# GNN attention prologue: count cast and degree sum shared between ScalarE and VectorE, first head's preparation issued ahead of the range-flag branch

A Trainium2 kernel in raw Bass, reviewed for correctness before it was run.

## The reference

~~~python
import numpy as np
import jax
import jax.numpy as jnp
def _softmax(x, axis=-1):
    return jax.nn.softmax(x, axis=axis)
def _gelu(x):
    return jax.nn.gelu(x, approximate=True)
def _silu(x):
    return jax.nn.silu(x)
def _sigmoid(x):
    return jax.nn.sigmoid(x)
def _layernorm(x, axis=-1, eps=1e-05):
    m = jnp.mean(x, axis=axis, keepdims=True)
    v = jnp.var(x, axis=axis, keepdims=True)
    return (x - m) / jnp.sqrt(v + eps)
def _scatter_add(tgt, idx, src, axis=0):
    return tgt.at[idx].add(src)
def _segment_sum(src, seg, n):
    return jax.ops.segment_sum(src, seg, n)
kernel_name = 'mk_gnn_ffn_d1_gnn_r8_0b0455'
def setup_inputs(seed: int=0):
    np.random.seed(seed)
    _w = jnp.asarray
    def _rec_inputs():
        import jax
        import jax.numpy as jnp
        _gk = jax.random.key(seed)
        x = -0.0001394 + 0.9999 * jax.random.normal(jax.random.fold_in(_gk, 1), (1250, 768), jnp.float32)
        src = jax.random.randint(jax.random.fold_in(_gk, 2), (20000,), 0, 1250, jnp.int32)
        dst = jnp.minimum((1250 * jax.random.uniform(jax.random.fold_in(_gk, 3), (20000,)) ** 2.0).astype(jnp.int32), 9999)
        _o = jnp.argsort(dst, stable=True)
        src = src[_o]
        dst = dst[_o]
        return (x, src, dst)
    x, src, dst = _rec_inputs()
    def _L0_gnn_setup():
        import jax, jax.numpy as jnp
        import numpy as np
        N = 6250
        E = 31250
        H = 12
        D = 64
        NEG_SLOPE = 0.2
        key = jax.random.key(seed)
        k1, k2, k3, k4, k5, k6, k7 = jax.random.split(key, 7)
        h = jax.random.normal(k1, (N, H * D), dtype=jnp.float32)
        src = jnp.concatenate([jnp.arange(N, dtype=jnp.int32), jax.random.randint(k2, (E - N,), 0, N, dtype=jnp.int32)])
        dst = jnp.concatenate([jnp.arange(N, dtype=jnp.int32), jax.random.randint(k3, (E - N,), 0, N, dtype=jnp.int32)])
        xav = 1.414 / np.sqrt(D)
        W_fc = jax.random.normal(k4, (D, D), dtype=jnp.float32) * xav
        attn_l = jax.random.normal(k5, (H, D), dtype=jnp.float32) * 0.15
        attn_r = jax.random.normal(k6, (H, D), dtype=jnp.float32) * 0.15
        W_res = jax.random.normal(k7, (D, D), dtype=jnp.float32) * xav
        return {'h': h, 'W_fc': W_fc, 'attn_l': attn_l, 'attn_r': attn_r, 'W_res': W_res, 'src': src, 'dst': dst}
    _L0_gnn_all = _L0_gnn_setup()
    _L0_gnn_in = {k: v for k, v in _L0_gnn_all.items() if k in ('W_fc', 'attn_l', 'attn_r', 'W_res')}
    del _L0_gnn_all
    def _L0_ffn_setup():
        import jax, jax.numpy as jnp
        import numpy as np
        E, TOPK = (32, 2)
        D, HID, BOT, OUT = (768, 256, 256, 768)
        B, S = (2, 128)
        key = jax.random.key(seed)
        ks = jax.random.split(key, 7)
        p = lambda k, shape: jax.random.normal(k, shape, dtype=jnp.float32) * 0.02
        return {'x': jax.random.normal(ks[0], (B, S, D), dtype=jnp.float32), 'gate_w': p(ks[1], (E, D)), 'W1': p(ks[2], (E, D, HID)), 'b1': jnp.zeros((E, HID), jnp.float32), 'W2': p(ks[3], (E, HID, HID)), 'b2': jnp.zeros((E, HID), jnp.float32), 'W3': p(ks[4], (E, HID, BOT)), 'b3': jnp.zeros((E, BOT), jnp.float32), 'Wl': p(ks[5], (E, BOT, OUT)), 'bl': jnp.zeros((E, OUT), jnp.float32)}
    _L0_ffn_all = _L0_ffn_setup()
    _L0_ffn_in = {k: v for k, v in _L0_ffn_all.items() if k in ('gate_w', 'W1', 'b1', 'W2', 'b2', 'W3', 'b3', 'Wl', 'bl')}
    del _L0_ffn_all
    return {'x': x, 'src': src, 'dst': dst, 'L0_gnn_W_fc': _L0_gnn_in['W_fc'], 'L0_gnn_attn_l': _L0_gnn_in['attn_l'], 'L0_gnn_attn_r': _L0_gnn_in['attn_r'], 'L0_gnn_W_res': _L0_gnn_in['W_res'], 'L0_ffn_gate_w': _L0_ffn_in['gate_w'], 'L0_ffn_W1': _L0_ffn_in['W1'], 'L0_ffn_b1': _L0_ffn_in['b1'], 'L0_ffn_W2': _L0_ffn_in['W2'], 'L0_ffn_b2': _L0_ffn_in['b2'], 'L0_ffn_W3': _L0_ffn_in['W3'], 'L0_ffn_b3': _L0_ffn_in['b3'], 'L0_ffn_Wl': _L0_ffn_in['Wl'], 'L0_ffn_bl': _L0_ffn_in['bl']}
def reference(x, src, dst, L0_gnn_W_fc, L0_gnn_attn_l, L0_gnn_attn_r, L0_gnn_W_res, L0_ffn_gate_w, L0_ffn_W1, L0_ffn_b1, L0_ffn_W2, L0_ffn_b2, L0_ffn_W3, L0_ffn_b3, L0_ffn_Wl, L0_ffn_bl):
    import jax
    import jax.numpy as jnp
    def _L0_gnn_ref(h, W_fc, attn_l, attn_r, W_res, src, dst):
        import jax, jax.numpy as jnp
        import numpy as np
        N = 6250
        E = 31250
        H = 12
        D = 64
        NEG_SLOPE = 0.2
        n = h.shape[0]
        hh = h.reshape(n, H, D)
        ft = jnp.einsum('nhd,ed->nhe', hh, W_fc)
        a1 = jnp.einsum('nhd,hd->nh', ft, attn_l)
        a2 = jnp.einsum('nhd,hd->nh', ft, attn_r)
        e = jax.nn.leaky_relu(a1[src] + a2[dst], negative_slope=NEG_SLOPE)
        m = jax.ops.segment_max(e, dst, num_segments=n)
        ee = jnp.exp(e - m[dst])
        denom = jax.ops.segment_sum(ee, dst, num_segments=n)
        alpha = ee / denom[dst]
        agg = jax.ops.segment_sum(alpha[:, :, None] * ft[src], dst, num_segments=n)
        res = jnp.einsum('nhd,ed->nhe', hh, W_res)
        return jax.nn.relu((res + agg).reshape(n, H * D))
    def _L0_ffn_ref(x, gate_w, W1, b1, W2, b2, W3, b3, Wl, bl):
        import jax, jax.numpy as jnp
        import numpy as np
        E, TOPK = (32, 2)
        D, HID, BOT, OUT = (768, 256, 256, 768)
        B, S = (2, 128)
        Bz, Sl, d = x.shape
        xt = x.reshape(-1, d)
        scores = jax.nn.softmax(xt @ gate_w.T, axis=-1)
        topk_w, topk_idx = jax.lax.top_k(scores, TOPK)
        topk_w = topk_w / (topk_w.sum(-1, keepdims=True) + 1e-20)
        gelu = lambda v: jax.nn.gelu(v, approximate=False)
        h = gelu(jnp.einsum('nd,edh->enh', xt, W1) + b1[:, None, :])
        h = gelu(jnp.einsum('enh,ehg->eng', h, W2) + b2[:, None, :])
        z = jnp.einsum('eng,egb->enb', h, W3) + b3[:, None, :]
        out_all = jnp.einsum('enb,ebo->eno', z, Wl) + bl[:, None, :]
        sel = jnp.take_along_axis(out_all.transpose(1, 0, 2), topk_idx[:, :, None], axis=1)
        y = (sel * topk_w[:, :, None]).sum(axis=1)
        return y.reshape(Bz, Sl, OUT)
    x = x + _L0_gnn_ref(_layernorm(x, axis=-1), L0_gnn_W_fc, L0_gnn_attn_l, L0_gnn_attn_r, L0_gnn_W_res, src, dst)
    x = x + _L0_ffn_ref(_layernorm(x, axis=-1)[None], L0_ffn_gate_w, L0_ffn_W1, L0_ffn_b1, L0_ffn_W2, L0_ffn_b2, L0_ffn_W3, L0_ffn_b3, L0_ffn_Wl, L0_ffn_bl)[0]
    return x
_drawn_inputs = setup_inputs
def setup_inputs(seed=0):
    import zlib
    import numpy as np
    out = dict(_drawn_inputs(seed))
    spreads = {'L0_ffn_b1': (0.0, 0.8),
     'L0_ffn_b2': (0.0, 0.8),
     'L0_ffn_b3': (0.0, 0.509),
     'L0_ffn_bl': (0.0, 0.8)}
    factors = {'L0_ffn_W1': 8.0, 'L0_ffn_W2': 8.0, 'L0_ffn_W3': 8.0, 'L0_ffn_Wl': 3.492}
    for name, (base, spread) in spreads.items():
        noise = np.random.default_rng([zlib.crc32(name.encode()), seed]).standard_normal(out[name].shape)
        drawn = base * np.exp(spread * noise) if base else spread * noise
        out[name] = jnp.asarray(drawn.astype(out[name].dtype))
    for name, factor in factors.items():
        out[name] = (out[name] * factor).astype(out[name].dtype)
    return out
~~~

## The kernel before

This version passed the check below.

Parts that the change does not touch are left out, as marked.

~~~python
from contextlib import ExitStack
import concourse.bass as bass
from concourse import mybir
ALU = mybir.AluOpType
ACT = mybir.ActivationFunctionType
AX = mybir.AxisListType
F32 = mybir.dt.float32
BF16 = mybir.dt.bfloat16
F16 = mybir.dt.float16
I32 = mybir.dt.int32
U32 = mybir.dt.uint32
RMAX = bass.bass_isa.ReduceOp.max
P = 128
SLOPE = 0.2
LN_EPS = 1e-5
GSIZE = 2
WIN = 48
CRING = 8
WSTEP = CRING // GSIZE
WRING = 2
SRING = 4
NEG = 4
WSLOTS = 4
MAX_RANGE = 80.0
MAX_COUNT = 256.0
FAR = 8192.0
class Chain:
    def __init__(self, eng, sem):
        self.eng, self.sem, self.n = eng, sem, 0
    def link(self, ins):
        ins.then_inc(self.sem, 1)
        self.n = self.n + 1
        self.eng.wait_ge(self.sem, self.n)
def at_col(a, i):
    return a[:, i:i + 1] if isinstance(i, int) else a[:, bass.ds(i, 1)]
def at_mid(a, i):
    return a[:, i] if isinstance(i, int) else a[:, bass.ds(i, 1)].squeeze(1)
def run(eng, n, body, chain=None, links=0, first=False):
    n0 = chain.n if chain else 0
    if first:
        body(0, False)
    with eng.Fori(int(first), n - 1) as q:
        if chain:
            chain.n = n0 + q * links
# ... lines 45 to 48 left out
def gnn_moe_kernel(nc, x, src, dst, W_fc, attn_l, attn_r, W_res, gate_w,
                   W1, b1, W2, b2, W3, b3, Wl, bl, out, h2_dram, y_dram, res_dram):
    N, F = x.shape
    H, D = attn_l.shape
    E = src.shape[0]
    NX, _, HID = W1.shape
    NT = -(-N // P)
    NP = NT * P
    LAST = N - (NT - 1) * P
    C6 = F // P
    HC = HID // P
    ET = E // P
    EREM = E - ET * P
    ETP = 160
    ET1 = ETP - P
    NG = ETP // GSIZE
    CW = NP + WIN
    KW = NT * WIN
    D1 = D + 1
    ITS = [(0, NT // 2), (NT // 2, NT)]
    PART = NT // 2 * P
    MORE = -(-N // WIN)
    OT = 2 * N // P
    assert NT == 10 and F == 768 and H == 12 and D == 64 and NX == 32 and HID == 256
    with ExitStack() as ctx:
        def sb(name, shape, dt=F32):
            return ctx.enter_context(nc.sbuf_tensor(name, shape, dt))
        def sem(name):
            return ctx.enter_context(nc.semaphore(name))
        banks = [ctx.enter_context(nc.psum_tensor(f"bank{i}", [P, 512], F32)) for i in range(6)]
        duo = ctx.enter_context(nc.psum_tensor("duo", [P, 2, 512], F32))
        ft = sb("ft", [P, NT * H * D1])
        xp_mem = sb("xp_mem", [P, 2 * 1950 + 1300])
        c_mem = sb("c_mem", [P, NT * CW])
        cbf_mem = sb("cbf_mem", [P, NT * NP // 2])
        agg = sb("agg", [P, NT * H * D1])
        w_mem = sb("w_mem", [P, 16 * HID])
        ft4 = ft[:, :].rearrange("p (t h e) -> p t h e", t=NT, h=H)
        agg4 = agg[:, :].rearrange("p (t h e) -> p t h e", t=NT, h=H)
        xt = [agg[:, F * i:F * (i + 1)] for i in range(2)]
# ... lines 89 to 119 left out
        YR = 4
        ypair = [agg[:, 2 * F * i:2 * F * (i + 1)] for i in range(YR)]
        xres = [[xp_mem[:, F * (2 * k + i):F * (2 * k + i + 1)] for i in range(2)] for k in range(2)]
        def carve(mem, at_float, shape, dt=F32, parts=P):
            n = 1
            for d in shape:
# ... lines 126 to 269 left out
        MK = 8 + 5 * NG
        WH = 17
        W0, WT = 4, 6 + WH * H
        XS = 58
# ... lines 274 to 281 left out
        def _(sp):
# ... lines 283 to 338 left out
            load_expert(2, 2)
            with sp.Fori(1, NX // WSLOTS) as q:
                for s in range(WSLOTS):
                    sp.wait_ge(l4_done, q * WSLOTS + (s + 1 - WSLOTS))
                    load_expert(q * WSLOTS + s, s)
            sp.wait_ge(flag3_ready, 1)
            with sp.If(sp.value_load(flags[0:1, 2:3]) > 0):
                with sp.Fori(0, OT) as j:
                    sp.wait_ge(extra_step, j * XK + (X0 + 1))
                    e = sp.snap(sp.value_load(at_col(ov_exi[0:1, :], j)), min_val=0, max_val=NX - 1)
                    for tile, w in ((w1s, W1), (w2s, W2), (w3s, W3), (wls, Wl)):
                        sp.dma_start(tile[0].rearrange("p c m -> p (c m)"),
                                     w[bass.ds(e, 1), :, :].squeeze(0)
                                     .rearrange("(p c) m -> p (c m)", p=P)).then_inc(ex_in_w, 16)
                sp.wait_ge(extra_step, X0 + OT * XK + 1)
# ... lines 354 to 368 left out
        def _(pool):
            g = nc.gpsimd
            ch = Chain(pool, pool_chain)
            pool.sem_inc(xp_ready, 1)
            g.memset(edges[:, 2, :], 16000).then_inc(edges_zeroed, 1)
            g.memset(edges[:, 3, :], N - 1).then_inc(edges_zeroed, 1)
# ... lines 375 to 384 left out
            g.memset(c_mem[:, :], 0.0).then_inc(counts_zeroed, 1)
            ch.link(g.memset(ones_b[:, :], 1.0))
            ch.link(g.affine_select(out=before[:, :], in_=ones_b[:, :], compare_op=ALU.is_ge, fill=0.0,
                                    base=-1, pattern=[[1, P]], channel_multiplier=-1))
            for tile, pat in ((iota_x, [[1, NX]]),):
                ch.link(g.iota(tile[:, :], pattern=pat, base=0, channel_multiplier=0,
                               allow_small_or_imprecise_dtypes=True))
            ch.link(g.iota(pair_id[:, :], pattern=[[2 * P, NT], [1, 2]], base=1, channel_multiplier=2,
                           allow_small_or_imprecise_dtypes=True))
            ch.link(g.affine_select(out=valid[:, :], in_=ones_f[:, 0:1], compare_op=ALU.is_ge, fill=0.0,
                                    base=LAST - 1, pattern=[[0, 1]], channel_multiplier=-1))
            ch.link(g.memset(ft4[:, :, :, D:D1].rearrange("p t h e -> p (t h) e"), 1.0))
            pool.sem_inc(const2_ready, 1)
            pool.wait_ge(far_ready, 1)
            g.partition_all_reduce(far_all[:, :], far[:, :], P, RMAX).then_inc(far_all_ready, 1)
            pool.wait_ge(red_ready, 2)
            g.partition_all_reduce(allr[:, 0:2], red[:, 0:2], P, RMAX).then_inc(allr_ready, 1)
            pool.wait_ge(red_ready, 3)
            g.partition_all_reduce(allr[:, 2:3], red[:, 2:3], P, RMAX).then_inc(allr_ready, 1)
            pool.wait_ge(e_ready, 1)
            pool.wait_ge(ft_ready, 2 * NT)
            pool.wait_ge(flag2_ready, 1)
            with pool.If(pool.value_load(flags[0:1, 1:2]) < 1):
                with pool.Fori(0, H // 2) as hh:
                    for s in range(2):
                        h = hh * 2 + s
                        pool.wait_ge(xp_ready, h + 1)
                        for b in range(2):
                            g.tensor_tensor(x12[:, :, b, :], ft4[:, :, bass.ds(h, 1), :].squeeze(2),
                                            e12[:, b, :, bass.ds(h, 1)].broadcast_to([P, NT, D1]), ALU.mult)\
                                .then_inc(x_made, 1)
                        pool.wait_ge(hi_ready, h + 1)
                        g.tensor_tensor(x12, x12, xp[s][:, :, 0], ALU.subtract).then_inc(rest_made, 1)
                        pool.wait_ge(mid_ready, h + 1)
                        g.tensor_tensor(xp[s][:, :, 2], x12, xp[s][:, :, 1], ALU.subtract).then_inc(xp_ready, 1)
            pool.wait_ge(slots_ready, 1)
            for i in range(2):
                pool.wait_ge(h2_out[i], 16 * (NT // 2))
            pool.wait_ge(h2_turned, 2 + NT)
            for i in range(2):
                g.memset(xg[i], 0.0).then_inc(xg_zeroed, 1)
            pool.wait_ge(xg_zeroed, 2)
            token_bound = pool.to_reg(NP - 1)
            row_bound = pool.to_reg(2 * NP - 1)
            def gather(e, b):
                ch.link(g.tensor_copy(gi[b][:, :], at_col(slot_g, e)))
                pool.sem_inc(gathers_begun, 1)
                g.indirect_dma_start(xg[b], None, h2_dram, bass.IndirectOffsetOnAxis(gi[b][:, 0:1], 0),
                                     bounds_check=token_bound, oob_is_err=False).then_inc(xg_in[b], 16)
            def scatter(e, b):
                ch.link(g.tensor_copy(so[b][:, :], at_col(slot_s, e)))
                pool.wait_ge(ya_ready, e + 1)
                pool.wait_ge(yd_ready, e + 1)
                pool.sem_inc(scatters_begun, 1)
                g.indirect_dma_start(y_dram, bass.IndirectOffsetOnAxis(so[b][:, 0:1], 0), ys[b], None,
                                     bounds_check=row_bound, oob_is_err=False).then_inc(y_out[b], 16)
            gather(0, 0)
# ... lines 442 to 454 left out
            with pool.If(pool.value_load(flags[0:1, 2:3]) > 0):
                g.iota(iota_o, pattern=[[1, OT]], base=0, channel_multiplier=0,
                       allow_small_or_imprecise_dtypes=True).then_inc(extra_step, 1)
                pool.wait_ge(y_out[0], NX // 2 * 16)
                with pool.Fori(0, OT) as j:
                    pool.wait_ge(extra_step, j * XK + (X0 + 1))
                    g.tensor_copy(gi[0][:, :], at_col(ov_g, j)).then_inc(extra_step, 1)
# ... lines 462 to 464 left out
                    pool.sem_inc(gathers_begun, 1)
                    g.indirect_dma_start(xg[0], None, h2_dram, bass.IndirectOffsetOnAxis(gi[0][:, 0:1], 0),
                                         bounds_check=token_bound, oob_is_err=False).then_inc(ex_in_x, 16)
                    pool.wait_ge(extra_step, j * XK + (X0 + XK - 1))
                    pool.sem_inc(scatters_begun, 1)
                    g.indirect_dma_start(y_dram, bass.IndirectOffsetOnAxis(so[0][:, 0:1], 0), ys[0], None,
                                         bounds_check=row_bound, oob_is_err=False).then_inc(ex_out, 16)
                    pool.wait_ge(ex_out, j * 16 + 16)
                    pool.sem_inc(extra_step, 2)
        @block.vector
        def _(dve):
# ... lines 476 to 484 left out
            dve.wait_ge(edges_float, 2)
            v.tensor_reduce(tmin[:, 0:1], edges_f[:, 1, :], AX.X, ALU.min).then_inc(edges_float, 1)
            v.tensor_reduce(tmin[0:ET1, 1:2], edges_f[0:ET1, 3, :], AX.X, ALU.min).then_inc(edges_float, 1)
            dve.wait_ge(edges_turned, 1)
            link(v.tensor_copy(lo_row[0:1, :], banks[1][0:1, 0:ETP]))
# ... lines 490 to 503 left out
            link(v.scalar_tensor_tensor(key[:, :], jt_f[:, :], float(WIN), dd[:, :], ALU.mult, ALU.add))
            v.tensor_reduce(far[:, :], pen[:, :], AX.X, ALU.max).then_inc(far_ready, 1)
            v.tensor_tensor(key[:, :], key[:, :], pen[:, :], ALU.add).then_inc(key_ready, 1)
            dve.wait_ge(bd_turned, 1)
# ... lines 508 to 549 left out
            def norm(t, xin, hout, var_ready, sd_ready, done):
# ... lines 551 to 556 left out
                link(v.reciprocal(rstd[:, :], sd[:, :]))
                v.tensor_scalar(hout, xin, mv[:, 0:1], rstd[:, 0:1], ALU.subtract, ALU.mult).then_inc(done, 1)
            def norm1(t, s, q):
                dve.wait_ge(x_in[s], q * 16 + 16)
# ... lines 561 to 575 left out
            QT = ETP // CRING // NT
            assert QT == 2 and QT * NT * CRING == ETP
            for t in range(NT):
                with dve.Fori(QT * t, QT * t + 1) as q:
                    windows(q, False)
                if t >= 1:
# ... lines 582 to 584 left out
                if t < NT - 1:
                    with dve.Fori(QT * t + 1, QT * t + 2) as q:
                        windows(q, False)
                else:
# ... lines 589 to 594 left out
            with dve.If(dve.value_load(flags[0:1, 0:1]) > 0):
                with dve.Fori(0, MORE) as p_:
                    n = p_ * MK
                    for i, make in enumerate((
                            lambda: v.tensor_scalar(dd, dd, float(WIN), None, ALU.subtract),
                            lambda: v.tensor_scalar(lo_min[0:1, :], lo_min[0:1, :], float(WIN), float(N),
                                                    ALU.add, ALU.min),
# ... lines 602 to 608 left out
                        make().then_inc(more_step, 1)
                    with dve.Fori(0, NG) as gq:
                        m = n + gq * 5
                        dve.wait_ge(more_step, m + 9)
                        v.tensor_tensor(oha[:, 0:GSIZE, :], iota_p[:, :].unsqueeze(1).broadcast_to([P, GSIZE, P]),
                                        jp_h[:, bass.ds(gq * GSIZE, GSIZE)].unsqueeze(2)
                                        .broadcast_to([P, GSIZE, P]), ALU.is_equal).then_inc(more_step, 1)
                        for r in range(GSIZE):
                            v.tensor_scalar(ohb[:, r, :], iota_k[:, :], at_col(key, gq * GSIZE + r), None,
                                            ALU.is_equal).then_inc(more_step, 1)
                        lo = dve.value_load(at_col(lo_int[0:1, :], gq), min_val=0, max_val=N)
                        dve.wait_ge(more_step, m + 13)
                        v.tensor_tensor(c32[:, :, bass.ds(lo, WIN)], c32[:, :, bass.ds(lo, WIN)],
                                        banks[0][:, 0:KW].rearrange("p (t n) -> p t n", t=NT), ALU.add)\
                            .then_inc(more_step, 1)
                dve.wait_ge(more_step, 1 + MORE * MK)
            dve.sem_inc(counts_added, 1)
            dve.wait_ge(res_copied, 3 * NT)
            v.tensor_reduce(red[:, 0:1], a12[:, :, 0:H], AX.XY, ALU.max).then_inc(red_ready, 1)
            link(v.tensor_scalar(na1[:, :, :], a12[:, :, 0:H], -1.0, None, ALU.mult))
            v.tensor_reduce(red[:, 1:2], na1[:, :, :], AX.XY, ALU.max).then_inc(red_ready, 1)
            dve.wait_ge(allr_ready, 1)
            link(v.tensor_scalar(nA[:, 0:1], allr[:, 0:1], -1.0, None, ALU.mult))
            link(v.tensor_scalar(nA[:, 1:2], allr[:, 0:1], -SLOPE, None, ALU.mult))
            link(v.tensor_scalar(sA[:, :, :], a12[:, :, H:2 * H], allr[:, 0:1], None, ALU.add))
            link(v.tensor_scalar(fa[:, 0], sA[:, :, :], 1.0 - SLOPE, 0.0, ALU.mult, ALU.min))
            v.tensor_scalar(fa[:, 1], sA[:, :, :], SLOPE - 1.0, 0.0, ALU.mult, ALU.min).then_inc(fa_ready, 1)
            dve.wait_ge(small_turned, 1)
            v.tensor_copy(gateT[:, :, :], banks[3][:, 0:C6 * NX].rearrange("p (c n) -> p c n", c=C6))\
                .then_inc(smallT_ready, 1)
            v.tensor_copy(bT[:, :, :, :].rearrange("p k c n -> p (k c n)"),
                          banks[3][:, C6 * NX:C6 * NX + 3 * HC * NX]).then_inc(smallT_ready, 1)
            dve.wait_ge(counts_ready, NT)
            v.tensor_reduce(red[:, 2:3], degree[:, :], AX.X, ALU.max).then_inc(red_ready, 1)
            dve.wait_ge(allr_ready, 2)
            link(v.tensor_tensor(flag_f[:, 0:1], allr[0:1, 0:1], allr[0:1, 1:2], ALU.add))
            link(v.tensor_scalar(flag_f[:, 1:2], flag_f[:, 0:1], MAX_RANGE, None, ALU.is_gt))
            link(v.tensor_scalar(flag_f[:, 2:3], allr[0:1, 2:3], MAX_COUNT, None, ALU.is_gt))
            link(v.tensor_tensor(flag_f[:, 3:4], flag_f[:, 1:2], flag_f[:, 2:3], ALU.max))
            v.tensor_copy(flags[0:1, 1:2], flag_f[:, 3:4]).then_inc(flag2_ready, 1)
            dve.wait_ge(flag2_ready, 1)
            dve.wait_ge(e_ready, 1)
            for i in range(2):
                dve.wait_ge(res_out[i], 16 * (NT // 2))
            def masks(h, i, add):
                lo, hi = ITS[i]
                dve.wait_ge(a2b_ready, h * 4 + (2 if i == 0 else 4))
                dve.wait_ge(sums_done, h * NT + (ITS[0][1] if i == 0 else NT))
                for jt in range(NT):
                    v.scalar_tensor_tensor(mask[i][:, jt, :], a2b[:, lo * P:hi * P], at_col(na1[:, jt, :], h),
                                           cbf[:, jt, lo * P:hi * P], ALU.is_ge, ALU.mult).then_inc(compared, 1)
                    if jt in (4, 7, 9):
                        add((4, 7, 9).index(jt))
                dve.wait_ge(compared, h * (2 * NT) + (2 * NT + (i + 1) * NT))
                v.tensor_tensor(nmask[i][:, NEG:NT], mask[i][:, NEG:NT], cbf[:, NEG:NT, lo * P:hi * P],
                                ALU.subtract).then_inc(mask_ready, 1)
                add(3)
                add(4)
            def add_sum(h, s, t):
                r = (s * NT + t) % SRING
                dve.wait_ge(t2_ready, h * NT + (t + 1))
                v.scalar_tensor_tensor(at_mid(agg4[:, t], h), banks[r][:, 0:D1], at_col(f12[:, 0, t, :], h),
                                       t2[:, r, :], ALU.mult, ALU.subtract).then_inc(sums_added, 1)
            def heads(hh, last):
                for s in range(2):
                    h = hh * 2 + s
                    masks(h, 1, lambda t: add_sum(h, s, t))
                    if last and s == 1:
# ... lines 677 to 681 left out
            with dve.If(wide < 1):
                for i, (lo, hi) in enumerate(ITS):
                    v.tensor_scalar(nmask[i][:, 0:NEG], cbf[:, 0:NEG, lo * P:hi * P], -1.0, None, ALU.mult)\
                        .then_inc(neg_ready, 1)
                masks(0, 0, lambda jt: None)
                run(dve, H // 2, heads)
                dve.wait_ge(sums_added, SRING + H * NT)
            with dve.Else():
                with dve.Fori(0, NT) as t:
                    n = t * WT + W0
                    dve.wait_ge(wide_step, n + 1)
                    v.tensor_copy(c_in, c32[:, :, bass.ds(t * P, P)]).then_inc(wide_step, 1)
                    dve.wait_ge(wide_step, n + 3)
                    for i in range(3):
                        m = min(512, NP - 512 * i)
                        v.tensor_copy(c_row[:, 512 * i:512 * i + m], banks[i][:, 0:m]).then_inc(wide_step, 1)
                    dve.wait_ge(wide_step, n + 6)
                    v.tensor_scalar(none_row, c_row, 0.0, -3e38, ALU.is_equal, ALU.mult).then_inc(wide_step, 1)
                    with dve.Fori(0, H) as h:
                        c = n + h * WH + 7
                        dve.wait_ge(wide_step, c + 2)
                        for i in range(3):
                            m = min(512, NP - 512 * i)
                            v.tensor_scalar(e_row[:, 512 * i:512 * i + m], banks[3 + i][:, 0:m],
                                            a12[:, bass.ds(t, 1), bass.ds(h + H, 1)].squeeze(1), None, ALU.add)\
                                .then_inc(wide_step, 1)
                        dve.wait_ge(wide_step, c + 5)
# ... lines 709 to 712 left out
                        dve.wait_ge(wide_step, c + 7)
                        v.tensor_reduce(m_row[:, :], p_row, AX.X, ALU.max).then_inc(wide_step, 1)
                        dve.wait_ge(wide_step, c + 8)
                        v.tensor_scalar(e_row, e_row, m_row[:, 0:1], 0.0, ALU.subtract, ALU.min)\
# ... lines 717 to 726 left out
                        v.tensor_copy(agg4[:, bass.ds(t, 1), bass.ds(h, 1), :].squeeze(1).squeeze(1),
                                      duo[:, 0, 0:D1]).then_inc(wide_step, 1)
                dve.wait_ge(wide_step, 1 + W0 + NT * WT)
            dve.sem_inc(attention_done, 1)
# ... lines 731 to 743 left out
            def tiles2(q, last):
                for s in range(2):
# ... lines 746 to 750 left out
                    dve.wait_ge(logits_done, t + 1)
                    v.tensor_copy(at_mid(lg, t), banks[4 + s][:, 0:NX]).then_inc(logits_read, 1)
            x1_norm(0, 0, 0)
            for q in range(NT // 2):
# ... lines 755 to 759 left out
            v.tensor_tensor(ex[:, :, :], lg[:, :, :], mx8[:, :, 0:1].broadcast_to([P, NT, NX]), ALU.subtract)\
                .then_inc(ex_lg, 1)
            v.tensor_tensor(ex1[:, :], mx8[:, :, 1], mx8[:, :, 0], ALU.subtract).then_inc(ex_in, 1)
            link(v.tensor_copy(ixf[:, :, :], ix8[:, :, 0:2]))
            for k in range(2):
# ... lines 765 to 790 left out
            for k in range(2):
                link(v.tensor_tensor(rkm[:, :, :], mk[:, :, k, :], rk[:, :, :], ALU.mult))
                link(v.tensor_reduce(rank[:, :, k], rkm[:, :, :], AX.X, ALU.add))
            v.tensor_reduce(rank_max[:, :], rank[:, :, :], AX.XY, ALU.max).then_inc(rank_max_ready, 1)
            for n in range(2 * NT):
                if n >= 4:
# ... lines 797 to 835 left out
            with dve.If(dve.value_load(flags[0:1, 2:3]) > 0):
# ... lines 837 to 884 left out
                then(v.tensor_tensor(ov_f, ov_f, ov_v[:, 0, :], ALU.add))
                then(v.tensor_scalar(ov_f, ov_f, 1.0, None, ALU.subtract))
                then(v.tensor_copy(ov_s, ov_f))
                then(v.tensor_single_scalar(ov_g, ov_s, 1, ALU.logical_shift_right))
                assert step[0] == X0 + 1, step[0]
                with dve.Fori(0, OT) as j:
                    n = j * XK + (X0 + 1)
                    e = dve.value_load(at_col(ov_exi[0:1, :], j), min_val=0, max_val=NX - 1)
# ... lines 893 to 917 left out
        def _(act):
            a = nc.scalar
            def deviation(t, var_ready, sd_ready):
                act.wait_ge(var_ready, t + 1)
                a.activation(sd[:, :], ve[:, :], ACT.Sqrt).then_inc(sd_ready, 1)
            deviation(0, var1_ready, sd1_ready)
            def tiles1(q, last):
                for s in range(2):
                    t = q * 2 + s
                    act.wait_ge(h_turned, t + 3)
                    for i in range(2):
                        a.activation(hTt[s][:, 3 * i:3 * i + 3, :],
                                     duo[:, i, 0:3 * P].rearrange("p (c n) -> p c n", c=3), ACT.Copy)\
                            .then_inc(hT_ready, 1)
                    if not (last and s == 1):
                        deviation(t + 1, var1_ready, sd1_ready)
                    act.wait_ge(ft_done, t * 2 + 1)
                    a.activation(at_mid(ft4, t)[:, 0:8, 0:D], banks[2][:, :].rearrange("p (h e) -> p h e", e=D),
                                 ACT.Copy).then_inc(ft_ready, 1)
                    a.activation(at_mid(ft4, t)[:, 8:H, 0:D],
                                 banks[3][:, 0:4 * D].rearrange("p (h e) -> p h e", e=D), ACT.Copy)\
                        .then_inc(ft_ready, 1)
            run(act, NT // 2, tiles1)
            act.wait_ge(counts_added, 1)
            for jt in range(NT):
                a.activation(cbf[:, jt, :], c32[:, jt, 0:NP], ACT.Copy, accum_out=degree[:, jt:jt + 1])\
                    .then_inc(counts_ready, 1)
            act.wait_ge(fa_ready, 1)
            for b in range(2):
                a.activation(e12[:, b], a12[:, :, 0:H], ACT.Exp, bias=nA[:, b:b + 1],
                             scale=1.0 if b == 0 else SLOPE).then_inc(e_made, 1)
            a.activation(f12[:, :, :, :].rearrange("p b t h -> p (b t h)"),
                         fa[:, :, :, :].rearrange("p b t h -> p (b t h)"), ACT.Exp).then_inc(e_made, 1)
            act.wait_ge(a2_turned, 1)
            for i in range(3):
                n = min(512, NP - 512 * i)
                a.activation(a2T[:, 512 * i:512 * i + n], banks[i][0:H, 0:n], ACT.Copy).then_inc(a2T_ready, 1)
            act.wait_ge(e_made, 3)
            act.sem_inc(e_ready, 1)
            act.wait_ge(a2T_ready, 3)
            def pick(h):
                act.wait_ge(a2_spread, h)
                a.activation(a2m[:, :], a2T[:, :], ACT.Copy, scale=at_col(ident[0:H, :], h)).then_inc(a2m_ready, 1)
            def spread0(h):
                act.wait_ge(a2_spread, h + 1)
                act.wait_ge(compared, h * (2 * NT) + NT)
                a.activation(a2b[:, 0:512], banks[4][:, :], ACT.Copy).then_inc(a2b_ready, 1)
                a.activation(a2b[:, 512:PART], duo[:, 0, 0:PART - 512], ACT.Copy).then_inc(a2b_ready, 1)
            def spread1(h):
                act.wait_ge(compared, h * (2 * NT) + 2 * NT)
                a.activation(a2b[:, PART:1024], duo[:, 0, PART - 512:512], ACT.Copy).then_inc(a2b_ready, 1)
                a.activation(a2b[:, 1024:NP], duo[:, 1, 0:NP - 1024], ACT.Copy).then_inc(a2b_ready, 1)
            def high(h, s):
                act.wait_ge(x_made, h * 2 + 2)
                act.wait_ge(sums_done, h * NT)
                a.activation(xp[s][:, :, 0], x12, ACT.Copy).then_inc(hi_ready, 1)
            def middle(h, s):
                act.wait_ge(rest_made, h + 1)
                a.activation(xp[s][:, :, 1], x12, ACT.Copy).then_inc(mid_ready, 1)
            def second_sums(h, s, ts):
                for t in ts:
                    r = (s * NT + t) % SRING
                    act.wait_ge(sums_done, h * NT + (t + 1 + NT))
                    a.activation(t2[:, r, :], banks[r][:, D1:2 * D1], ACT.Copy,
                                 scale=at_col(f12[:, 1, t, :], h)).then_inc(t2_ready, 1)
            def heads(hh, last):
                for s in range(2):
                    h = hh * 2 + s
                    more = not (last and s == 1)
                    if more:
                        spread0(h + 1)
                        high(h + 1, 1 - s)
                    second_sums(h, s, range(0, NT // 2))
                    if more:
                        middle(h + 1, 1 - s)
                        spread1(h + 1)
                        if not (last and s == 0):
                            pick(h + 2)
                    second_sums(h, s, range(NT // 2, NT))
            act.wait_ge(flag2_ready, 1)
            with act.If(act.value_load(flags[0:1, 1:2]) < 1):
                pick(0)
                spread0(0)
                spread1(0)
                pick(1)
                high(0, 0)
                middle(0, 0)
                run(act, H // 2, heads)
            with act.Else():
                act.wait_ge(wide_step, 2)
                for i in range(3):
                    n = min(512, NP - 512 * i)
                    a.activation(a2T[:, 512 * i:512 * i + n], banks[i][0:H, 0:n], ACT.Copy).then_inc(wide_step, 1)
                with act.Fori(0, NT) as t:
                    with act.Fori(0, H) as h:
                        c = t * WT + h * WH + (W0 + 7)
                        act.wait_ge(wide_step, c)
                        a.activation(a2m[:, :], a2T[:, :], ACT.Copy, scale=at_col(ident[0:H, :], h))\
                            .then_inc(wide_step, 1)
                        act.wait_ge(wide_step, c + 9)
                        a.activation(e_row, e_row, ACT.Exp).then_inc(wide_step, 1)
            deviation(0, var2_ready, sd2_ready)
            def tiles2(q, last):
                for s in range(2):
                    t = q * 2 + s
                    if not (last and s == 1):
                        deviation(t + 1, var2_ready, sd2_ready)
                    act.wait_ge(h2_turned, t + 3)
# ... lines 1026 to 1037 left out
            for i in range(3):
                n = min(512, NP - 512 * i)
                a.activation(gmT[:, 512 * i:512 * i + n], banks[1 + i][0:NX, 0:n], ACT.Copy).then_inc(gmT_ready, 1)
            def turn(e, b):
# ... lines 1042 to 1080 left out
        def _(pe):
            T = nc.tensor
# ... lines 1083 to 1145 left out
            with pe.If(pe.value_load(flags[0:1, 0:1]) > 0):
                pe.sem_inc(more_step, 1)
                with pe.Fori(0, MORE) as p_:
                    with pe.Fori(0, NG) as gq:
                        pe.wait_ge(more_step, p_ * MK + gq * 5 + 12)
                        for k in range(GSIZE):
# ... lines 1152 to 1168 left out
            ins.then_inc(small_turned, 1)
            def spread(h):
                pe.wait_ge(a2m_ready, h + 1)
                pe.wait_ge(a2b_ready, h * 4)
                T.matmul(banks[4][:, :], ones_f[0:H, :], a2m[:, 0:512], start=True, stop=True)
                T.matmul(duo[:, 0, :], ones_f[0:H, :], a2m[:, 512:1024], start=True, stop=True)
                T.matmul(duo[:, 1, 0:NP - 1024], ones_f[0:H, :], a2m[:, 1024:NP], start=True, stop=True)\
                    .then_inc(a2_spread, 1)
            def heads(hh, last):
                for s in range(2):
                    h = hh * 2 + s
                    if not (last and s == 1):
                        spread(h + 1)
                    pe.wait_ge(xp_ready, h + 2)
                    for i, (lo, hi) in enumerate(ITS):
                        pe.wait_ge(mask_ready, h * 2 + (i + 1))
                        for t in range(lo, hi):
                            r = (s * NT + t) % SRING
                            pe.wait_ge(sums_added, h * NT + (t + 1))
                            cols = slice((t - lo) * P, (t - lo + 1) * P)
                            for jt in range(NT):
                                both = 2 if jt < NEG else 1
                                for k in range(3):
                                    T.matmul(banks[r][:, 0:both * D1], mask[i][:, jt, cols],
                                             xp[s][:, jt, k, 0:both].rearrange("p b e -> p (b e)"),
                                             start=(jt == 0 and k == 0), stop=False)
                            for jt in range(NT):
                                for k in range(3):
                                    ins = T.matmul(banks[r][:, D1:2 * D1], nmask[i][:, jt, cols],
                                                   xp[s][:, jt, k, 1, :], start=False,
                                                   stop=(jt == NT - 1 and k == 2))
                            ins.then_inc(sums_done, 1)
            pe.wait_ge(a2T_ready, 3)
            pe.wait_ge(smallT_ready, 2)
            pe.wait_ge(flag2_ready, 1)
            with pe.If(pe.value_load(flags[0:1, 1:2]) < 1):
                spread(0)
                pe.wait_ge(neg_ready, 2)
                run(pe, H // 2, heads)
            with pe.Else():
                pe.sem_inc(wide_step, 1)
                for t in range(NT):
                    ins = T.transpose(banks[t // 4][0:H, P * (t % 4):P * (t % 4) + P], a12[:, t, 0:H], ident[:, :])
                ins.then_inc(wide_step, 1)
                with pe.Fori(0, NT) as t:
                    n = t * WT + W0
                    pe.wait_ge(wide_step, n + 2)
                    for jt in range(NT):
                        ins = T.transpose(banks[jt // 4][:, P * (jt % 4):P * (jt % 4) + P], c_in[:, jt, :],
                                          ident[:, :])
                    ins.then_inc(wide_step, 1)
                    with pe.Fori(0, H) as h:
                        c = n + h * WH + 7
                        pe.wait_ge(wide_step, c + 1)
                        for i in range(3):
                            m = min(512, NP - 512 * i)
                            ins = T.matmul(banks[3 + i][:, 0:m], ones_f[0:H, :], a2m[:, 512 * i:512 * i + m],
                                           start=True, stop=True)
                        ins.then_inc(wide_step, 1)
                        pe.wait_ge(wide_step, c + 11)
                        for jt in range(NT):
                            ins = T.transpose(banks[jt // 4][:, P * (jt % 4):P * (jt % 4) + P],
                                              p_row[:, jt * P:(jt + 1) * P], ident[:, :])
                        ins.then_inc(wide_step, 1)
                        pe.wait_ge(wide_step, c + 15)
                        for jt in range(NT):
                            ins = T.matmul(duo[:, 0, 0:D1], p_t[:, jt, :], at_mid(ft4[:, jt], h),
                                           start=(jt == 0), stop=(jt == NT - 1))
                        ins.then_inc(wide_step, 1)
            def tiles2(q, last):
# ... lines 1239 to 1362 left out
_INS = ['x', 'src', 'dst', 'L0_gnn_W_fc', 'L0_gnn_attn_l', 'L0_gnn_attn_r', 'L0_gnn_W_res', 'L0_ffn_gate_w',
        'L0_ffn_W1', 'L0_ffn_b1', 'L0_ffn_W2', 'L0_ffn_b2', 'L0_ffn_W3', 'L0_ffn_b3', 'L0_ffn_Wl', 'L0_ffn_bl']
_DEBUG = False
def kernel(**inputs):
# ... lines 1367 to 1372 left out
    for name in _INS:
        a = _np.ascontiguousarray(inputs[name])
        arrays[f"in_{name}"] = a
        args.append(nc.dram_tensor(f"in_{name}", a.shape, _mybir.dt.from_np(a.dtype), kind="ExternalInput").ap())
    n, f = inputs['x'].shape
    padded = -(-n // 128) * 128
    out = nc.dram_tensor("out", (n, f), _mybir.dt.float32, kind="ExternalOutput").ap()
    kind = "ExternalOutput" if _DEBUG else "Internal"
    h2 = nc.dram_tensor("h2", (padded, f), _mybir.dt.float32, kind=kind).ap()
    y = nc.dram_tensor("y", (2 * padded, f), _mybir.dt.float32, kind=kind).ap()
    res = nc.dram_tensor("res", (padded, f), _mybir.dt.float32, kind=kind).ap()
# ... lines 1384 to 1387 left out
~~~

## The change

The change shortens the stretch between the edge counts and the first attention head. VectorE takes over the bf16 cast and the degree sums for count tiles 6 to 9, so ScalarE handles only the first six. Head 0's work, which is the three-way bf16 split of its features and the spread of its destination scores, does not depend on which attention path is chosen. Pool, ScalarE and TensorE therefore issue it before they wait for `flag2_ready`, and the heads after it follow inside the branch as before.

~~~diff
--- before.py
+++ after.py
@@ -18,8 +18,9 @@
 CRING = 8
 WSTEP = CRING // GSIZE
 WRING = 2
 SRING = 4
+ACAST = 6
 NEG = 4
 WSLOTS = 4
 MAX_RANGE = 80.0
 MAX_COUNT = 256.0
@@ -402,22 +403,25 @@
             pool.wait_ge(red_ready, 3)
             g.partition_all_reduce(allr[:, 2:3], red[:, 2:3], P, RMAX).then_inc(allr_ready, 1)
             pool.wait_ge(e_ready, 1)
             pool.wait_ge(ft_ready, 2 * NT)
+            def parts(h, s):
+                pool.wait_ge(xp_ready, h + 1)
+                for b in range(2):
+                    g.tensor_tensor(x12[:, :, b, :], at_mid(ft4.rearrange("p t h e -> p h t e"), h),
+                                    at_mid(e12[:, b].rearrange("p t h -> p h t"), h).unsqueeze(2)
+                                    .broadcast_to([P, NT, D1]), ALU.mult).then_inc(x_made, 1)
+                pool.wait_ge(hi_ready, h + 1)
+                g.tensor_tensor(x12, x12, xp[s][:, :, 0], ALU.subtract).then_inc(rest_made, 1)
+                pool.wait_ge(mid_ready, h + 1)
+                g.tensor_tensor(xp[s][:, :, 2], x12, xp[s][:, :, 1], ALU.subtract).then_inc(xp_ready, 1)
+            parts(0, 0)
             pool.wait_ge(flag2_ready, 1)
             with pool.If(pool.value_load(flags[0:1, 1:2]) < 1):
-                with pool.Fori(0, H // 2) as hh:
+                parts(1, 1)
+                with pool.Fori(1, H // 2) as hh:
                     for s in range(2):
-                        h = hh * 2 + s
-                        pool.wait_ge(xp_ready, h + 1)
-                        for b in range(2):
-                            g.tensor_tensor(x12[:, :, b, :], ft4[:, :, bass.ds(h, 1), :].squeeze(2),
-                                            e12[:, b, :, bass.ds(h, 1)].broadcast_to([P, NT, D1]), ALU.mult)\
-                                .then_inc(x_made, 1)
-                        pool.wait_ge(hi_ready, h + 1)
-                        g.tensor_tensor(x12, x12, xp[s][:, :, 0], ALU.subtract).then_inc(rest_made, 1)
-                        pool.wait_ge(mid_ready, h + 1)
-                        g.tensor_tensor(xp[s][:, :, 2], x12, xp[s][:, :, 1], ALU.subtract).then_inc(xp_ready, 1)
+                        parts(hh * 2 + s, s)
             pool.wait_ge(slots_ready, 1)
             for i in range(2):
                 pool.wait_ge(h2_out[i], 16 * (NT // 2))
             pool.wait_ge(h2_turned, 2 + NT)
@@ -626,20 +630,23 @@
             dve.wait_ge(res_copied, 3 * NT)
             v.tensor_reduce(red[:, 0:1], a12[:, :, 0:H], AX.XY, ALU.max).then_inc(red_ready, 1)
             link(v.tensor_scalar(na1[:, :, :], a12[:, :, 0:H], -1.0, None, ALU.mult))
             v.tensor_reduce(red[:, 1:2], na1[:, :, :], AX.XY, ALU.max).then_inc(red_ready, 1)
+            v.tensor_reduce(degree[:, ACAST:NT], c32[:, ACAST:NT, 0:NP], AX.X, ALU.add)\
+                .then_inc(counts_ready, NT - ACAST)
             dve.wait_ge(allr_ready, 1)
             link(v.tensor_scalar(nA[:, 0:1], allr[:, 0:1], -1.0, None, ALU.mult))
             link(v.tensor_scalar(nA[:, 1:2], allr[:, 0:1], -SLOPE, None, ALU.mult))
             link(v.tensor_scalar(sA[:, :, :], a12[:, :, H:2 * H], allr[:, 0:1], None, ALU.add))
             link(v.tensor_scalar(fa[:, 0], sA[:, :, :], 1.0 - SLOPE, 0.0, ALU.mult, ALU.min))
             v.tensor_scalar(fa[:, 1], sA[:, :, :], SLOPE - 1.0, 0.0, ALU.mult, ALU.min).then_inc(fa_ready, 1)
+            v.tensor_copy(cbf[:, ACAST:NT, :], c32[:, ACAST:NT, 0:NP]).then_inc(counts_ready, 1)
             dve.wait_ge(small_turned, 1)
             v.tensor_copy(gateT[:, :, :], banks[3][:, 0:C6 * NX].rearrange("p (c n) -> p c n", c=C6))\
                 .then_inc(smallT_ready, 1)
             v.tensor_copy(bT[:, :, :, :].rearrange("p k c n -> p (k c n)"),
                           banks[3][:, C6 * NX:C6 * NX + 3 * HC * NX]).then_inc(smallT_ready, 1)
-            dve.wait_ge(counts_ready, NT)
+            dve.wait_ge(counts_ready, NT + 1)
             v.tensor_reduce(red[:, 2:3], degree[:, :], AX.X, ALU.max).then_inc(red_ready, 1)
             dve.wait_ge(allr_ready, 2)
             link(v.tensor_tensor(flag_f[:, 0:1], allr[0:1, 0:1], allr[0:1, 1:2], ALU.add))
             link(v.tensor_scalar(flag_f[:, 1:2], flag_f[:, 0:1], MAX_RANGE, None, ALU.is_gt))
@@ -938,9 +945,9 @@
                                  banks[3][:, 0:4 * D].rearrange("p (h e) -> p h e", e=D), ACT.Copy)\
                         .then_inc(ft_ready, 1)
             run(act, NT // 2, tiles1)
             act.wait_ge(counts_added, 1)
-            for jt in range(NT):
+            for jt in range(ACAST):
                 a.activation(cbf[:, jt, :], c32[:, jt, 0:NP], ACT.Copy, accum_out=degree[:, jt:jt + 1])\
                     .then_inc(counts_ready, 1)
             act.wait_ge(fa_ready, 1)
             for b in range(2):
@@ -993,16 +1000,16 @@
                         spread1(h + 1)
                         if not (last and s == 0):
                             pick(h + 2)
                     second_sums(h, s, range(NT // 2, NT))
+            pick(0)
+            high(0, 0)
+            spread0(0)
+            middle(0, 0)
+            spread1(0)
             act.wait_ge(flag2_ready, 1)
             with act.If(act.value_load(flags[0:1, 1:2]) < 1):
-                pick(0)
-                spread0(0)
-                spread1(0)
                 pick(1)
-                high(0, 0)
-                middle(0, 0)
                 run(act, H // 2, heads)
             with act.Else():
                 act.wait_ge(wide_step, 2)
                 for i in range(3):
@@ -1199,11 +1206,11 @@
                                                    stop=(jt == NT - 1 and k == 2))
                             ins.then_inc(sums_done, 1)
             pe.wait_ge(a2T_ready, 3)
             pe.wait_ge(smallT_ready, 2)
+            spread(0)
             pe.wait_ge(flag2_ready, 1)
             with pe.If(pe.value_load(flags[0:1, 1:2]) < 1):
-                spread(0)
                 pe.wait_ge(neg_ready, 2)
                 run(pe, H // 2, heads)
             with pe.Else():
                 pe.sem_inc(wide_step, 1)
~~~

## The check

The check is the build for the chip, then a run in the instruction-level simulator with its race detector on. The run must end, and the outputs must be finite and agree with the reference within bounds. The ways it can end:

A. it passes
B. a data race: two accesses to the same memory (SBUF, PSUM or DRAM) that nothing orders, a PSUM bank conflict among them
C. a semaphore race: a wait that different increments can meet, or an increment or clear that is not ordered with a wait and can change what the wait sees
D. deadlock or hang: instructions wait on each other for ever, whether the build finds the cycle, the simulator stops, or the run times out
E. NaN or inf turns up in an output or on the way
F. wrong values: finite, but they differ from the reference by more than the check allows
G. a read of memory that was never written or still holds another tile's data, or an access out of bounds
H. the build refuses the kernel: no space, an operand or instruction that the hardware rules do not allow, or a check of the builder such as low-precision accumulation
I. the chip stops the program with an error

## The review, before the run

**counts_ready.** ScalarE adds 6, from `for jt in range(ACAST)`. VectorE adds `NT - ACAST` = 4 on the reduce and 1 on the copy. The total is 11, and the visible wait is `dve.wait_ge(counts_ready, NT + 1)` = 11, so no subset of the increments meets it. It covers `degree`, `cbf` and every read of `c32` before masks are written. A hidden waiter at `NT` could pass without the copy, but no visible code has one. A compute increment of 4 is unusual; `sem_inc(extra_step, 2)` shows that steps other than 1 are used.

**c32, cbf, degree.** The two engines write disjoint tiles and columns. VectorE's reads follow `counts_added` and `dve.wait_ge(res_copied, 3 * NT)` in its own order. ScalarE already needed the window sums finished at `counts_added`, so they are finished here too. VectorE writes `cbf` tiles 6 to 9 later in its program than the `counts_added` point that formerly released ScalarE. Shapes agree: `[P,4,1280]` reduces over X to `[P,4]`. Small integer counts are exact in bf16 and in an fp32 sum.

**Pool, parts.** Both permuted views give `[P, NT, D1]`, for an integer `h` and for a register. The trips are 0, 1, then `Fori(1, 6)` with two each, so 12 heads. `xp_ready` starts at 1; head h waits for h+1 and adds 1. `x_made` reaches 2 for `high(0, 0)`.

`parts(0, 0)` comes after `pool.wait_ge(red_ready, 3)`. That places it after VectorE's waits for `small_turned` and for all the counts. Dropping `flag2_ready` in front of it loses only a few flag operations, so `x12` and `xp[0]` are ordered against earlier users of `xp_mem` as before.

**ScalarE.** `pick(0)` waits for nothing new and writes `a2m`. `high(0, 0)` waits for `x_made`, which brings Pool's ordering with it. `spread0(0)` and `spread1(0)` wait for `a2_spread` 1 and `compared` 10 and 20. `masks(0, 0)` makes ten increments and waits for 30, so `compared` is primed with 20 outside the branch. `pick(1)` waits for `a2_spread` 1 before it rewrites `a2m`.

**TensorE and PSUM.** `spread(0)` writes `banks[4]` and `duo`. It follows `pe.wait_ge(smallT_ready, 2)`, whose increments VectorE issues after its `res_copied` wait, so the projection results are out of PSUM. ScalarE's last `duo` read in `tiles1` precedes the final projections through `hT_ready`. `banks[3]` has been drained and `banks[0..2]` are covered by `a2T_ready`. No collision is found.

**Deadlock.** The chain is ScalarE casts and `pick(0)`, VectorE to `red_ready` 3, Pool `parts(0, 0)`, ScalarE `high`, Pool subtract, ScalarE `middle`. TensorE needs only `a2m_ready` 1, which `pick(0)` gives first. VectorE reaches `flag2_ready` with nothing from ScalarE after `a2T_ready`. No cycle.

**Wide branch.** Pool's last write to `xp[0][:, :, 2]` is not visibly ordered against the `Else` work on VectorE. It would matter if wide-path rows share `xp_mem`. These inputs do not go there: a1 has a spread near 1.7 per head, so its range is far below 80. Counts are summed per source (partitions are contracted with `xp`), about 16 on average against 256.

**Least trust: `pick(0)`.** It now writes `a2m` possibly while TensorE still transposes the gate and bias rows for `small_turned`, because since its casts ScalarE has waited only for `a2_turned`, `fa_ready` and its own results. If `a2m` were carved over those rows, this would be a race. `a2T`, its likely neighbour, was already written at that point in the passing version, and `xp_mem` is exactly filled by `xp` and `x12`. An overlap is unlikely but the carve lines are not shown.

Chances: A 80%, B 8%, C 3%, D 3%, E 0.5%, F 1.5%, G 1%, H 2.5%, I 0.5%.
Forecast: A.

## The result

The version passed the check.

## Which parts matter

Each of these was run through the same check:

- the change without its part at lines 406 to 419 (from `pool.wait_ge(flag2_ready, 1)`) of the kernel before: passed the check
- the change without its part at lines 630 to 636 (from `dve.wait_ge(allr_ready, 1)`) of the kernel before: deadlocked ("DeadlockException: Deadlock detected! / simulate(): machine quiescent with 14 timeline(s) still parked — deadlock: /   core 0 I-10062: parked on DeviceAcquire { device: Engine { engine: Pool, component: WAIT_STAGE }, role: OTHER, parts: DeviceParts { mask: 65535, mode: 0 } }")
- the change without its part at lines 641 to 641 (from `dve.wait_ge(counts_ready, NT)`) of the kernel before: failed with a semaphore race ("SemaphoreRace: DVE (I-2668) waits for semaphore $117 counts_ready >= 10, which can be met by Activation (I-4494) (incremented it to 1), Activation (I-4495) (incremented it to 2), Activation (I-4496) (incremented it to 3), Activation (I-4497) (incremented it to 4), Activation (I-4498) (incremented it to 5), Activation (I-4499) (incremented it to 6) and also by Activation (I-4494) (incremented it to 1), Activation (I-4495) (incremented it to 2), Activation (I-4496) (incremented it to 3), Activation (I-4497) (incremented it to 4), Activation (I-4498) (incre")

## Why

**counts_ready.** ScalarE adds 6 from `for jt in range(ACAST)`. VectorE adds 4 on `.then_inc(counts_ready, NT - ACAST)` and 1 on the copy into `cbf[:, ACAST:NT, :]`. The sum is 11, and `dve.wait_ge(counts_ready, NT + 1)` asks for 11, so only the full set meets it. Two runs decide this:

- With the wait left at 10, the check reported a semaphore race. Ten can be reached as 6 + 4, without the copy, or as 5 + 4 + 1, without ScalarE's last cast. In the second case, the next reduce over `degree` would not be ordered after the write of column 5. The quoted message names ScalarE's increments alone before it is cut short, so both sets are counted from the code.
- With both VectorE statements removed and the wait at 11, the count stops at 6 and the run deadlocked. In VectorE's order the missing increments come first, then the wait, then the third `red_ready`. Pool's `pool.wait_ge(red_ready, 3)` comes before `parts(0, 0)`, so Pool waits for VectorE, and VectorE waits for increments that no instruction makes. The message names a parked Pool instruction but not its wait; the link to this line is from the code.

**Data behind the count.** ScalarE and VectorE write disjoint tiles of `cbf` and disjoint columns of `degree`. The same wait orders both before the reduce and before `masks`. Counts are small integers, exact in an fp32 sum and in bf16 up to 256, which `MAX_COUNT` guards.

**No cycle from the early work.** In ScalarE's order the six casts come first, then the `a2T` copies, then `pick(0)` and `high(0, 0)`, which waits for `x_made` 2. Pool makes those after `red_ready` 3, which needs VectorE past `counts_ready` 11, and the increments which that count takes from ScalarE are the earlier casts. If the casts stood after `high(0, 0)`, ScalarE, Pool and VectorE would wait in a ring (not run). `flag2_ready` needs nothing from `pick(0)` or later, so no cycle on this path depends on whether Pool computes head 0 before or after the flag.

The run with the old Pool code confirms that: it passed. It also says which branch ran. There, the visible increments of `x_made` stand only inside `pool.If(pool.value_load(flags[0:1, 1:2]) < 1)`, while ScalarE waits for two of them outside any branch. On the wide path ScalarE would have stayed parked, so these inputs take the narrow path.

**Trip counts.** `xp_ready` starts at 1. `parts` runs for heads 0 and 1, then `pool.Fori(1, H // 2)` gives five trips of two, so 12 heads as before. ScalarE still does one pick, spread, high and middle for head 0, and TensorE one `spread(0)`.

**PSUM.** `spread(0)` writes `banks[4]` and `duo` after `pe.wait_ge(smallT_ready, 2)`, which VectorE signals after `dve.wait_ge(res_copied, 3 * NT)`. ScalarE reads them after `a2_spread` reaches 1. `pick(1)` rewrites `a2m` only after that too.

**Not settled.** The wide path was not run. There ScalarE's early `high(0, 0)` and `spread0(0)` need the early Pool and TensorE parts, or ScalarE would hang; the new code has both. Whether Pool's last write to `xp[0][:, :, 2]` overlaps a buffer of the wide path cannot be told from the visible lines. No run left out the ScalarE or the TensorE move alone.

## On a chip

The degree reduce raises `counts_ready` by 4 in one compute instruction, while the Trainium skill page "Trainium Kernel Development and Optimization" gives compute semaphores a step of 1; the simulator accepted the step, and a chip run is not shown. The wide path is open as well, which rests on the code and on the passing run with the old Pool part.

## The review in hindsight

The forecast was right. The deciding step was the sum "The total is 11, and the visible wait is `dve.wait_ge(counts_ready, NT + 1)` = 11, so no subset of the increments meets it." Both failing runs turn on exactly that sum. The deadlock paragraph was also sound: it followed ScalarE's casts through VectorE and Pool to `high` and showed that the flag needs nothing later from ScalarE, which the passing run with the old Pool code bears out.

One remark was incomplete. "A hidden waiter at `NT` could pass without the copy" names only one of the two short sets; 5 + 4 + 1 also makes 10 and skips a ScalarE cast.

The wide-branch paragraph estimated the range to show that the branch is not taken. It did not note that moving ScalarE's waits out of the branch makes the Pool and TensorE moves necessary on the wide path. The doubt about `a2m` was fairly marked as resting on the carve.

## What to carry to other kernels

When a job is split between engines that raise one semaphore, add up every increment with its step and check that a wait meant to cover the whole job asks for the full total. One too low was reported here as a semaphore race, and a total that the increments never reach was a deadlock. When waits move out of a conditional branch, check that each increment they need is also made on the other path; a passing run shows only the path that its inputs took.
